# A change to a kernel

A Trainium2 kernel in Tile for eight cores. Each change is traced through the code before it is run; then its result is given, and at the end why.

## The reference

~~~python
import numpy as np
import jax
import jax.numpy as jnp
def _softmax(x, axis=-1):
    return jax.nn.softmax(x, axis=axis)
def _gelu(x):
    return jax.nn.gelu(x, approximate=True)
def _silu(x):
    return jax.nn.silu(x)
def _sigmoid(x):
    return jax.nn.sigmoid(x)
def _layernorm(x, axis=-1, eps=1e-5):
    m = jnp.mean(x, axis=axis, keepdims=True)
    v = jnp.var(x, axis=axis, keepdims=True)
    return (x - m) / jnp.sqrt(v + eps)
def _scatter_add(tgt, idx, src, axis=0):
    return tgt.at[idx].add(src)
def _segment_sum(src, seg, n):
    return jax.ops.segment_sum(src, seg, n)
kernel_name = 'mk_adj_resnorm_d1_adj_256_13a3ee'
def setup_float32(seed: int = 0):
    np.random.seed(seed)
    _w = jnp.asarray
    def _rec_inputs():
        import jax
        import jax.numpy as jnp
        _gk = jax.random.key(0)
        x = 7.22e-05 + 1 * jax.random.normal(jax.random.fold_in(_gk, 1), (8, 4096, 256), jnp.float32)
        _w = (1.0 + jnp.arange(4096, dtype=jnp.float32)) ** -0.5
        _w = _w / _w.mean()
        _pij = jnp.clip(0.00195312 * _w[:, None] * _w[None, :], 0.0, 1.0)
        _a = jax.random.uniform(jax.random.fold_in(_gk, 2), (4096, 4096)) < _pij
        _a = jnp.logical_or(_a, jnp.swapaxes(_a, -1, -2))
        _a = jnp.logical_or(_a, jnp.eye(4096, dtype=bool))
        _af = _a.astype(jnp.float32)
        _af = _af * jax.random.uniform(jax.random.fold_in(_gk, 3), (4096, 4096), jnp.float32, 0.05, 0.119748)
        adj = _af
        return x, adj
    x, adj = _rec_inputs()
    def _L0_gnn_setup():
        import jax, jax.numpy as jnp
        import numpy as np
        B, N, F_IN, F_OUT = (8, 4096, 256, 256)
        key = jax.random.key(0)
        k1, k2, k3 = jax.random.split(key, 3)
        H = jax.random.normal(k1, (B, N, F_IN), dtype=jnp.float32)
        W = jax.random.normal(k2, (F_IN, F_OUT), dtype=jnp.float32) * (1.0 / np.sqrt(F_IN))
        A = jax.random.normal(k3, (N, N), dtype=jnp.float32) * (1.414 * np.sqrt(2.0 / (N + N)))
        return {'H': H, 'W': W, 'A': A}
    _L0_gnn_all = _L0_gnn_setup()
    _L0_gnn_in = {k: v for k, v in _L0_gnn_all.items() if k in ('W', )}
    del _L0_gnn_all
    return {
        "x": x,
        "adj": adj,
        "L0_gnn_W": _L0_gnn_in["W"],
    }
def reference_float32(x, adj, L0_gnn_W):
    import jax
    import jax.numpy as jnp
    def _L0_gnn_ref(H, W, A):
        import jax, jax.numpy as jnp
        import numpy as np
        B, N, F_IN, F_OUT = (8, 4096, 256, 256)
        HW = jnp.einsum('bnf,fo->bno', H, W)
        A_norm = jax.nn.relu((A + A.T) * 0.5)
        D = jnp.sum(A_norm, axis=1)
        D_safe = jnp.where(D > 0, D, 1.0)
        d_inv_sqrt = jnp.where(D > 0, D_safe ** (-0.5), 0.0)
        DAD = d_inv_sqrt[:, None] * A_norm * d_inv_sqrt[None, :]
        L_norm = jnp.eye(N, dtype=H.dtype) - DAD
        out = jnp.einsum('nm,bmo->bno', L_norm, HW)
        return jax.nn.relu(out)
    x = _layernorm(x + _L0_gnn_ref(x, L0_gnn_W, adj), axis=-1)
    return x
def setup_inputs():
    return {k: jnp.asarray(v).astype(jnp.bfloat16) for k, v in setup_float32(0).items()}
def reference(**inputs):
    out = reference_float32(**{k: v.astype(jnp.float32) for k, v in inputs.items()})
    return jax.tree.map(lambda v: v.astype(jnp.bfloat16), out)
~~~

## The kernel

This version passes the check below.

~~~python
from concourse import bass, mybir
from concourse.libnrt import PhysicalAddress, get_dma_mask_from_physical, logical_to_physical_core_id
from concourse.masks import make_identity
ACT = mybir.ActivationFunctionType
ALU = mybir.AluOpType
F32 = mybir.dt.float32
BF16 = mybir.dt.bfloat16
B, N, F = 8, 4096, 256
P = 128
G = 8
SL = N // G
J = SL // P
BP = B // 2
GROUPS = [list(range(8))]
def input_shard_spec():
    return {"x": (None, ("core_a", "core_b", "hbm"), None)}
def kernel(tc, ins, outs):
    nc = tc.nc
    x, adj, w, out = ins["x"], ins["adj"], ins["L0_gnn_W"], outs[0]
    pid = nc.partition_id()
    from contextlib import ExitStack, contextmanager
    with ExitStack() as ctx:
        const = ctx.enter_context(tc.tile_pool(name="const", bufs=1))
        big = ctx.enter_context(tc.tile_pool(name="big", bufs=1))
        ident = const.tile([P, P], BF16, name="ident")
        make_identity(nc, ident[:])
        wt = const.tile([P, 2, F], BF16, name="wt")
        nc.sync.dma_start(out=wt[:], in_=w.rearrange("(c p) o -> p c o", p=P))
        xo = big.tile([P, B, J, F], BF16, name="xo")
        def load_x(bp):
            nc.sync.dma_start(
                out=xo[:, 2 * bp:2 * bp + 2].rearrange("p b j f -> p b (j f)"),
                in_=x[2 * bp:2 * bp + 2].rearrange("b (p j) f -> p b (j f)", j=J),
            )
        load_x(0)
        load_x(1)
        eps = const.tile([P, 1], F32, name="eps")
        nc.vector.memset(eps[:], 1e-5)
        warm = const.tile([P, 1], F32, name="warm")
        nc.scalar.activation(warm[:], eps[:], ACT.Sqrt)
        ones = const.tile([P, J], BF16, name="ones")
        nc.vector.memset(ones[:], 1.0)
        zeros = const.tile([P, P], BF16, name="zeros")
        nc.vector.memset(zeros[:], 0.0)
        S = big.tile([P, G * J, SL], BF16, name="S")
        hown = [big.tile([P, J, 2 * F], BF16, name=f"hown{bp}") for bp in range(BP)]
        blk = [big.tile([P, 2, G, 2 * F], BF16, name=f"blk{n}") for n in range(4)]
        S1 = big.tile([P, G, 2, 2 * P], BF16, name="S1")
        S2 = big.tile([P, G, 2, 2 * P], BF16, name="S2")
        S4 = big.tile([P, G, 2, 2 * P], BF16, name="S4")
        Sv = S[:].rearrange("p (g j) n -> p g j n", g=G)
        A11, A12 = Sv[:, :, 0:2, 0:2 * P], Sv[:, :, 2:4, 0:2 * P]
        A21, A22 = Sv[:, :, 0:2, 2 * P:4 * P], Sv[:, :, 2:4, 2 * P:4 * P]
        def row_combos(g):
            nc.vector.tensor_tensor(out=S1[:, g], in0=A21[:, g], in1=A22[:, g], op=ALU.add)
            nc.vector.tensor_tensor(out=S2[:, g], in0=S1[:, g], in1=A11[:, g], op=ALU.subtract)
            nc.vector.tensor_tensor(out=S4[:, g], in0=A12[:, g], in1=S2[:, g], op=ALU.subtract)
            nc.vector.tensor_tensor(out=A21[:, g], in0=A11[:, g], in1=A21[:, g], op=ALU.subtract)
        hsp = ctx.enter_context(tc.tile_pool(name="hsp", bufs=4))
        slab = ctx.enter_context(tc.tile_pool(name="slab", bufs=8))
        dsum = const.tile([P, J], F32, name="dsum")
        dinv = const.tile([P, J], F32, name="dinv")
        dneg = const.tile([P, J], F32, name="dneg")
        def project(bp, pools):
            xtp, pst, psa = pools
            for j2 in range(J // 2):
                xt = xtp.tile([P, 2, 2, 2, P], BF16, name="xt")
                for jj in range(2):
                    pt = pst.tile([P, 2, 2, P], BF16, name="pt")
                    for b in range(2):
                        for c in range(2):
                            nc.tensor.transpose(
                                pt[:, b, c],
                                xo[:, 2 * bp + b, 2 * j2 + jj, c * P:(c + 1) * P],
                                ident[:])
                    nc.scalar.copy(xt[:, jj], pt[:])
                for jj in range(2):
                    ph = psa.tile([P, 2 * F], F32, name="pa")
                    for b in range(2):
                        for c in range(2):
                            nc.tensor.matmul(
                                ph[:, b * F:(b + 1) * F], lhsT=xt[:, jj, b, c],
                                rhs=wt[:, c], start=c == 0, stop=c == 1)
                    if jj:
                        nc.vector.tensor_copy(hown[bp][:, 2 * j2 + jj], ph[:])
                    else:
                        nc.scalar.copy(hown[bp][:, 2 * j2 + jj], ph[:])
        psm0 = ctx.enter_context(tc.tile_pool(name="psm0", bufs=1, space=bass.MemoryType.PSUM))
        with ExitStack() as st:
            stage = st.enter_context(tc.tile_pool(name="stage", bufs=4, reuse_waits="tile"))
            xtp = st.enter_context(tc.tile_pool(name="xtp", reuse_waits="tile", bufs=2))
            pst = st.enter_context(tc.tile_pool(name="pst", reuse_waits="tile", bufs=2, space=bass.MemoryType.PSUM))
            psa = st.enter_context(tc.tile_pool(name="psa", reuse_waits="tile", bufs=3, space=bass.MemoryType.PSUM))
            psd = st.enter_context(tc.tile_pool(name="psd", reuse_waits="tile", bufs=1, space=bass.MemoryType.PSUM))
            pools = (xtp, pst, psa)
            arow = adj[bass.ds(pid * SL, SL), :].rearrange("(p i) (g m) -> g p i m", i=J, g=G)
            acol = adj[:, bass.ds(pid * SL, SL)].rearrange("(g p j) n -> g p j n", g=G, j=J)
            ars, acs = [], []
            with tc.manual_schedule(engines={mybir.EngineType.SP}):
                for g in range(G):
                    ar = stage.tile([P, J, SL], BF16, name="ar")
                    ac = stage.tile([P, J, SL], BF16, name="ac")
                    nc.sync.dma_start(out=ac[:], in_=acol[g])
                    nc.sync.dma_start(out=ar[:], in_=arow[g])
                    ars.append(ar)
                    acs.append(ac)
                load_x(2)
                load_x(3)
            dps = psd.tile([P, J], F32, name="dps")
            nc.tensor.matmul(dps[:], lhsT=zeros[:], rhs=ones[:], start=True, stop=False)
            def degree(k):
                for i in range(J):
                    nc.tensor.matmul(dps[:, i:i + 1], lhsT=S[:, k, i * P:(i + 1) * P], rhs=ones[:, 0:1],
                                     start=False, stop=k == G * J - 1 and i == J - 1)
            LAG = 3
            project(0, pools)
            project(1, pools)
            for g in range(G):
                for j in range(J):
                    pa = psa.tile([P, SL], F32, name="pa")
                    nc.tensor.matmul(pa[:], lhsT=ident[:],
                                     rhs=acs[g][:, j].rearrange("m (p i) -> m i p", i=J),
                                     start=True, stop=False)
                    for i in range(J):
                        nc.tensor.matmul(
                            pa[:, i * P:(i + 1) * P],
                            lhsT=ars[g][:, i].rearrange("n (p j) -> n j p", j=J)[:, j],
                            rhs=ident[:], start=False, stop=i == J - 1)
                    k = g * J + j
                    if j < 3:
                        nc.scalar.activation(S[:, k], pa[:], ACT.Relu)
                    else:
                        nc.vector.tensor_scalar(S[:, k], pa[:], 0.0, None, op0=ALU.max)
                    if k >= LAG:
                        degree(k - LAG)
                if g:
                    row_combos(g - 1)
            for k in range(G * J - LAG, G * J):
                degree(k)
            def gather(quads):
                with tc.collective(replica_groups=GROUPS, shared_outs=[t[:] for _, _, t in quads],
                                   sems=2 * len(quads)) as cc:
                    incs = []
                    for q, (bp, half, t) in enumerate(quads):
                        for jj in range(2):
                            j = 2 * half + jj
                            hs = hsp.tile([P, 2 * F], BF16, name="hs")
                            nc.vector.tensor_scalar(hs[:], hown[bp][:, j], dinv[:, j:j + 1], None,
                                                    op0=ALU.mult)
                            incs.append(cc.remote_dma_broadcast_einops(
                                t[:, jj], hs[:], remote_sem=cc.sems[2 * q + jj],
                                repeat="R p f -> S p R f"))
                    for q, (bp, half, t) in enumerate(quads):
                        for jj in range(2):
                            cc.wait_inc(cc.sems[2 * q + jj], incs[2 * q + jj], acquire=[t[:, jj]])
            with tc.high_priority():
                nc.vector.tensor_copy(dsum[:], dps[:])
                nc.vector.scalar_tensor_tensor(dsum[:], dsum[:], 0.0, dsum[:], op0=ALU.is_le, op1=ALU.add)
                nc.vector.reciprocal(dsum[:], dsum[:])
                nc.scalar.activation(dinv[:], dsum[:], ACT.Sqrt)
                gather([(0, 0, blk[0]), (0, 1, blk[1]), (1, 0, blk[2]), (1, 1, blk[3])])
            nc.vector.tensor_scalar(dneg[:], dinv[:], -1.0, None, op0=ALU.mult)
            row_combos(G - 1)
            project(2, pools)
            project(3, pools)
        late = ctx.enter_context(tc.tile_pool(name="late", bufs=1))
        work = ctx.enter_context(tc.tile_pool(name="work", bufs=3))
        small = ctx.enter_context(tc.tile_pool(name="small", bufs=4))
        psm = ctx.enter_context(tc.tile_pool(name="psm", bufs=6, space=bass.MemoryType.PSUM))
        X = late.tile([P, 2, G, 2 * F], BF16, name="X")
        FULL = (0, 2 * F)
        def product(a, t, pool, by_half=False, parts=((0, FULL), (1, FULL))):
            tiles = [pool.tile([P, 2 * F], F32, name=f"pm{n}" if pool is psm0 else "pm") for n in range(len(parts))]
            steps = [(n, jj) for n in range(len(parts)) for jj in range(2)]
            if by_half:
                steps.sort(key=lambda s: s[1])
            for n, jj in steps:
                i, (lo, hi) = parts[n]
                for g in range(G):
                    nc.tensor.matmul(
                        tiles[n][:, lo:hi], lhsT=a[:, g, jj, i * P:(i + 1) * P], rhs=t[:, jj, g, lo:hi],
                        start=jj == 0 and g == 0, stop=jj == 1 and g == G - 1)
            return tiles
        def combine(dst, a, b, op, *halves):
            for jj, gh in halves:
                s = slice(gh * G // 2, (gh + 1) * G // 2)
                nc.vector.tensor_tensor(out=dst[:, jj, s], in0=a[:, jj, s], in1=b[:, jj, s], op=op)
        def scaled_add(dst, pm, row, add):
            nc.vector.scalar_tensor_tensor(dst, pm, dneg[:, row:row + 1], add, op0=ALU.mult, op1=ALU.add)
        class Piece:
            def __init__(self, pm, row, add, bp, bs, on_act=True):
                self.pm, self.row, self.add, self.bp, self.bs = pm, row, add, bp, bs
                self.on_act = on_act
                nb = self.nb = len(bs)
                c = slice(bs[0] * F, (bs[-1] + 1) * F)
                self.y = y = work.tile([P, 2, F], F32, name="y")
                self.o = slab.tile([P, nb, F], BF16, name="o")
                self.rs = rs = small.tile([P, 2], F32, name="rs")
                scaled_add(y[:, :nb].rearrange("p b f -> p (b f)"), pm[:, c], row, add[:, c])
                if on_act:
                    self.mu = mu = small.tile([P, 2], F32, name="mu")
                    sq = small.tile([P, 2], F32, name="sq")
                    for b in range(nb):
                        nc.vector.scalar_tensor_tensor(
                            y[:, b], y[:, b], 0.0, xo[:, 2 * bp + bs[b], row],
                            op0=ALU.max, op1=ALU.add, accum_out=mu[:, b:b + 1])
                    nc.vector.tensor_scalar(mu[:, :nb], mu[:, :nb], -1.0 / F, None, op0=ALU.mult)
                    for b in range(nb):
                        nc.scalar.activation(self.o[:, b], y[:, b], ACT.Square, bias=mu[:, b:b + 1],
                                             accum_out=sq[:, b:b + 1])
                    nc.scalar.activation(rs[:, :nb], sq[:, :nb], ACT.Sqrt, bias=eps[:], scale=1.0 / F)
                    return
                nc.vector.scalar_tensor_tensor(
                    y[:, :nb], y[:, :nb], 0.0, xo[:, 2 * bp + bs[0]:2 * bp + bs[-1] + 1, row],
                    op0=ALU.max, op1=ALU.add)
                st = small.tile([P, 2, 6], F32, name="st")
                self.mv = mv = small.tile([P, 2, 2], F32, name="mv")
                for b in range(nb):
                    nc.vector.bn_stats(st[:, b], y[:, b])
                for b in range(nb):
                    nc.vector.bn_aggr(mv[:, b], st[:, b])
                nc.scalar.activation(rs[:, :nb], mv[:, :nb, 1], ACT.Sqrt, bias=eps[:])
            def normalise(self):
                nb, rs, o, y = self.nb, self.rs, self.o, self.y
                nc.vector.reciprocal(rs[:, :nb], rs[:, :nb])
                if not self.on_act:
                    for b in range(nb):
                        nc.vector.tensor_scalar(o[:, b], y[:, b], self.mv[:, b, 0:1], rs[:, b:b + 1],
                                                op0=ALU.subtract, op1=ALU.mult)
                    return
                ms = small.tile([P, 2], F32, name="ms")
                nc.vector.tensor_tensor(out=ms[:, :nb], in0=self.mu[:, :nb], in1=rs[:, :nb], op=ALU.mult)
                for b in range(nb):
                    nc.scalar.activation(o[:, b], y[:, b], ACT.Identity, bias=ms[:, b:b + 1], scale=rs[:, b:b + 1])
        names = iter(range(100))
        @contextmanager
        def outputs(shapes, room=None):
            if room is None:
                lands = [nc.dram_tensor(f"land{next(names)}", [G, P, nb, F], BF16) for nb in shapes]
                shared = [t[:] for t in lands]
                lands = [t[:].rearrange("r p b f -> p r b f") for t in lands]
            else:
                flat = room[:].rearrange("p j g o -> p (j g o)")
                ends = [sum(shapes[:n]) * G * F for n in range(len(shapes) + 1)]
                lands = [flat[:, lo:hi].rearrange("p (r b f) -> p r b f", r=G, f=F)
                         for lo, hi in zip(ends, ends[1:])]
                shared = [flat[:, :ends[-1]]]
            with tc.collective(replica_groups=GROUPS, shared_outs=shared, sems=len(lands),
                               stream="out", alternate_barrier_sems=True) as cc:
                yield cc, iter(zip(lands, cc.sems)), room is None
        def send(target, piece):
            o, row, bp, bs = piece.o, piece.row, piece.bp, piece.bs
            cc, free, in_dram = target
            slots, sem = next(free)
            for arm in tc.SwitchCoreId([mybir.EngineType.Pool], n=256):
                rank = arm.logical % 8
                if rank == 0:
                    cc.wait_entry_barrier(synchronizes=[slots])
                    total = 0
                    for r in range(1, 8):
                        src = logical_to_physical_core_id(arm.logical + r, arm.node_id_4, trn_type="TRN2")
                        total += bin(get_dma_mask_from_physical(src, arm.pa.phys)).count("1")
                    cc.wait_inc(sem, total, acquire=[slots[:, 1:G]])
                else:
                    dst = logical_to_physical_core_id(arm.logical - rank, arm.node_id_4, trn_type="TRN2")
                    pa = PhysicalAddress.from_phys(dst)
                    cc.remote_dma(
                        slots[:, rank].rearrange("p b f -> p (b f)"), o[:].rearrange("p b f -> p (b f)"),
                        remote_sem=sem, pid=pa.pnc, routing_id=pa.rid,
                        dma_engine_mask=get_dma_mask_from_physical(arm.pa.phys, dst))
            dst = out[2 * bp + bs[0]:2 * bp + bs[-1] + 1].rearrange("b (q i) f -> q b i f", i=J)[:, :, row]
            nc.sync.dma_start(out=dst[:P], in_=o[:], cond=pid == 0)
            if in_dram:
                nc.sync.dma_start(out=dst[P:], in_=slots[:, 1:G].rearrange("p r b f -> (r p) b f"), cond=pid == 0)
            else:
                for n in range(len(bs)):
                    nc.sync.dma_start(out=dst[P:, n].rearrange("(r p) f -> p r f", p=P), in_=slots[:, 1:G, n],
                                      cond=pid == 0)
        both = (0, 1)
        ALL = ((0, 0), (0, 1), (1, 0), (1, 1))
        def absorb(pm, i, *qs):
            for q, row in qs:
                scaled_add(q[i][:], pm[i][:], row + i, q[i][:])
        def unit(u):
            L, R = 2 * u, 2 * u + 1
            B11, B21, B12, B22, T = (blk[0], blk[1], blk[2], blk[3], X) if u == 0 else (blk[0], blk[3], X, blk[2], blk[1])
            Q11, Q12, Q21, Q22 = [[late.tile([P, 2 * F], F32, name=f"q{n}{i}") for i in range(2)] for n in range(4)]
            room = lambda t: None if u == 0 else t
            P1 = product(A11, B11, psm0, by_half=u == 0)
            for i in range(2):
                scaled_add(Q11[i][:], P1[i][:], i, hown[L][:, i])
                scaled_add(Q12[i][:], P1[i][:], i, hown[R][:, i])
                scaled_add(Q21[i][:], P1[i][:], 2 + i, hown[L][:, 2 + i])
                scaled_add(Q22[i][:], P1[i][:], 2 + i, hown[R][:, 2 + i])
            P2 = product(A12, B21, psm)
            combine(T, B12, B11, ALU.subtract, *ALL[:2])
            c0 = Piece(P2[0], 0, Q11[0], L, both)
            combine(T, B12, B11, ALU.subtract, *ALL[2:])
            c0.normalise()
            c1 = Piece(P2[1], 1, Q11[1], L, both)
            with outputs((2, 2), room(B11)) as target:
                send(target, c0)
                c1.normalise()
                send(target, c1)
            P5 = product(S1, T, psm)
            combine(B12, B22, B12, ALU.subtract, *ALL[:2])
            absorb(P5, 0, (Q22, 2), (Q12, 0))
            combine(B12, B22, B12, ALU.subtract, *ALL[2:])
            absorb(P5, 1, (Q22, 2), (Q12, 0))
            P3 = product(S4, B22, psm)
            combine(T, B22, T, ALU.subtract, *ALL)
            absorb(P3, 0, (Q12, 0))
            if u == 0:
                gather([(2, 0, B11), (2, 1, B22)])
            combine(B21, B21, T, ALU.subtract, *ALL[:3])
            absorb(P3, 1, (Q12, 0))
            combine(B21, B21, T, ALU.subtract, *ALL[3:])
            P6 = product(S2, T, psm)
            c0 = Piece(P6[0], 0, Q12[0], R, both)
            absorb(P6, 0, (Q22, 2), (Q21, 2))
            c0.normalise()
            c1 = Piece(P6[1], 1, Q12[1], R, both)
            absorb(P6, 1, (Q22, 2), (Q21, 2))
            with outputs((2, 2), room(B22)) as target:
                send(target, c0)
                c1.normalise()
                send(target, c1)
            P7 = product(A21, B12, psm)
            c0 = Piece(P7[0], 2, Q22[0], R, both)
            absorb(P7, 0, (Q21, 2))
            c0.normalise()
            c1 = Piece(P7[1], 3, Q22[1], R, both)
            absorb(P7, 1, (Q21, 2))
            if u == 0:
                c1.normalise()
                gather([(3, 0, T), (3, 1, B12)])
                P4 = product(A22, B21, psm)
                d0 = Piece(P4[0], 2, Q21[0], L, both)
                d0.normalise()
                d1 = Piece(P4[1], 3, Q21[1], L, both)
                d1.normalise()
                with outputs((2, 2, 2, 2)) as target:
                    for piece in (c0, c1, d0, d1):
                        send(target, piece)
            else:
                with outputs((2, 2), T) as target:
                    send(target, c0)
                    c1.normalise()
                    send(target, c1)
                P4 = product(A22, B21, psm, parts=((0, FULL), (1, (0, F)), (1, (F, 2 * F))))
                with outputs((2, 1, 1), B12) as target:
                    d0 = Piece(P4[0], 2, Q21[0], L, both, on_act=False)
                    d0.normalise()
                    send(target, d0)
                    d1 = Piece(P4[1], 3, Q21[1], L, (0,), on_act=False)
                    d1.normalise()
                    send(target, d1)
                    d2 = Piece(P4[2], 3, Q21[1], L, (1,), on_act=False)
                    d2.normalise()
                    send(target, d2)
        with tc.manual_schedule(engines={mybir.EngineType.DVE}):
            unit(0)
            unit(1)
~~~

## The check

Each version is built for the chip and then run in the instruction-level simulator with its race detector on. The run must end, and the outputs must be finite and agree with the reference within bounds. A version can fail by a data race, a semaphore race, a deadlock, NaN or inf, wrong values, a read of memory that it has not written, or a refusal by the build. The simulator fills memory that was never written with NaN and refuses most reads of bytes that still belong to an earlier tile. Tile gives a tile its slot at its first write; tiles of one tag take their slots in the order in which the code first writes them, while other ready work may be reordered; a deadlock over slots is found when the kernel is built.

## Change 1, to the kernel above

~~~diff
--- before.py
+++ after.py
@@ -61,34 +61,37 @@
         dsum = const.tile([P, J], F32, name="dsum")
         dinv = const.tile([P, J], F32, name="dinv")
         dneg = const.tile([P, J], F32, name="dneg")
-        def project(bp, pools):
+        def project(bps, pools, dve_share):
             xtp, pst, psa = pools
-            for j2 in range(J // 2):
-                xt = xtp.tile([P, 2, 2, 2, P], BF16, name="xt")
-                for jj in range(2):
-                    pt = pst.tile([P, 2, 2, P], BF16, name="pt")
-                    for b in range(2):
-                        for c in range(2):
-                            nc.tensor.transpose(
-                                pt[:, b, c],
-                                xo[:, 2 * bp + b, 2 * j2 + jj, c * P:(c + 1) * P],
-                                ident[:])
-                    nc.scalar.copy(xt[:, jj], pt[:])
-                for jj in range(2):
-                    ph = psa.tile([P, 2 * F], F32, name="pa")
-                    for b in range(2):
-                        for c in range(2):
-                            nc.tensor.matmul(
-                                ph[:, b * F:(b + 1) * F], lhsT=xt[:, jj, b, c],
-                                rhs=wt[:, c], start=c == 0, stop=c == 1)
-                    if jj:
-                        nc.vector.tensor_copy(hown[bp][:, 2 * j2 + jj], ph[:])
-                    else:
-                        nc.scalar.copy(hown[bp][:, 2 * j2 + jj], ph[:])
+            todo = [(bp, j) for bp in bps for j in range(J)]
+            xts = []
+            def turn(bp, j):
+                pt = pst.tile([P, 2, 2, P], BF16, name="pt")
+                for b in range(2):
+                    for c in range(2):
+                        nc.tensor.transpose(pt[:, b, c], xo[:, 2 * bp + b, j, c * P:(c + 1) * P], ident[:])
+                xt = xtp.tile([P, 2, 2, P], BF16, name="xt")
+                nc.scalar.copy(xt[:], pt[:])
+                xts.append(xt)
+            def multiply(n, bp, j):
+                ph = psa.tile([P, 2 * F], F32, name="pa")
+                for b in range(2):
+                    for c in range(2):
+                        nc.tensor.matmul(ph[:, b * F:(b + 1) * F], lhsT=xts[n][:, b, c],
+                                         rhs=wt[:, c], start=c == 0, stop=c == 1)
+                if n % 4 < dve_share:
+                    nc.vector.tensor_copy(hown[bp][:, j], ph[:])
+                else:
+                    nc.scalar.copy(hown[bp][:, j], ph[:])
+            for n in range(len(todo) + 2):
+                if n < len(todo):
+                    turn(*todo[n])
+                if n >= 2:
+                    multiply(n - 2, *todo[n - 2])
         psm0 = ctx.enter_context(tc.tile_pool(name="psm0", bufs=1, space=bass.MemoryType.PSUM))
         with ExitStack() as st:
             stage = st.enter_context(tc.tile_pool(name="stage", bufs=4, reuse_waits="tile"))
-            xtp = st.enter_context(tc.tile_pool(name="xtp", reuse_waits="tile", bufs=2))
+            xtp = st.enter_context(tc.tile_pool(name="xtp", reuse_waits="tile", bufs=4))
             pst = st.enter_context(tc.tile_pool(name="pst", reuse_waits="tile", bufs=2, space=bass.MemoryType.PSUM))
             psa = st.enter_context(tc.tile_pool(name="psa", reuse_waits="tile", bufs=3, space=bass.MemoryType.PSUM))
             psd = st.enter_context(tc.tile_pool(name="psd", reuse_waits="tile", bufs=1, space=bass.MemoryType.PSUM))
@@ -112,57 +115,56 @@
                 for i in range(J):
                     nc.tensor.matmul(dps[:, i:i + 1], lhsT=S[:, k, i * P:(i + 1) * P], rhs=ones[:, 0:1],
                                      start=False, stop=k == G * J - 1 and i == J - 1)
-            LAG = 3
-            project(0, pools)
-            project(1, pools)
-            for g in range(G):
-                for j in range(J):
-                    pa = psa.tile([P, SL], F32, name="pa")
-                    nc.tensor.matmul(pa[:], lhsT=ident[:],
-                                     rhs=acs[g][:, j].rearrange("m (p i) -> m i p", i=J),
-                                     start=True, stop=False)
-                    for i in range(J):
-                        nc.tensor.matmul(
-                            pa[:, i * P:(i + 1) * P],
-                            lhsT=ars[g][:, i].rearrange("n (p j) -> n j p", j=J)[:, j],
-                            rhs=ident[:], start=False, stop=i == J - 1)
-                    k = g * J + j
-                    if j < 3:
-                        nc.scalar.activation(S[:, k], pa[:], ACT.Relu)
-                    else:
-                        nc.vector.tensor_scalar(S[:, k], pa[:], 0.0, None, op0=ALU.max)
-                    if k >= LAG:
-                        degree(k - LAG)
-                if g:
-                    row_combos(g - 1)
-            for k in range(G * J - LAG, G * J):
-                degree(k)
-            def gather(quads):
-                with tc.collective(replica_groups=GROUPS, shared_outs=[t[:] for _, _, t in quads],
-                                   sems=2 * len(quads)) as cc:
-                    incs = []
-                    for q, (bp, half, t) in enumerate(quads):
-                        for jj in range(2):
-                            j = 2 * half + jj
-                            hs = hsp.tile([P, 2 * F], BF16, name="hs")
-                            nc.vector.tensor_scalar(hs[:], hown[bp][:, j], dinv[:, j:j + 1], None,
-                                                    op0=ALU.mult)
-                            incs.append(cc.remote_dma_broadcast_einops(
-                                t[:, jj], hs[:], remote_sem=cc.sems[2 * q + jj],
-                                repeat="R p f -> S p R f"))
-                    for q, (bp, half, t) in enumerate(quads):
-                        for jj in range(2):
-                            cc.wait_inc(cc.sems[2 * q + jj], incs[2 * q + jj], acquire=[t[:, jj]])
-            with tc.high_priority():
-                nc.vector.tensor_copy(dsum[:], dps[:])
-                nc.vector.scalar_tensor_tensor(dsum[:], dsum[:], 0.0, dsum[:], op0=ALU.is_le, op1=ALU.add)
-                nc.vector.reciprocal(dsum[:], dsum[:])
-                nc.scalar.activation(dinv[:], dsum[:], ACT.Sqrt)
-                gather([(0, 0, blk[0]), (0, 1, blk[1]), (1, 0, blk[2]), (1, 1, blk[3])])
-            nc.vector.tensor_scalar(dneg[:], dinv[:], -1.0, None, op0=ALU.mult)
-            row_combos(G - 1)
-            project(2, pools)
-            project(3, pools)
+            with tc.manual_schedule(engines={mybir.EngineType.DVE}):
+                LAG = 3
+                project((0, 1), pools, 4)
+                for g in range(G):
+                    if g:
+                        row_combos(g - 1)
+                    for j in range(J):
+                        pa = psa.tile([P, SL], F32, name="pa")
+                        nc.tensor.matmul(pa[:], lhsT=ident[:],
+                                         rhs=acs[g][:, j].rearrange("m (p i) -> m i p", i=J),
+                                         start=True, stop=False)
+                        for i in range(J):
+                            nc.tensor.matmul(
+                                pa[:, i * P:(i + 1) * P],
+                                lhsT=ars[g][:, i].rearrange("n (p j) -> n j p", j=J)[:, j],
+                                rhs=ident[:], start=False, stop=i == J - 1)
+                        k = g * J + j
+                        if j < 3:
+                            nc.scalar.activation(S[:, k], pa[:], ACT.Relu)
+                        else:
+                            nc.vector.tensor_scalar(S[:, k], pa[:], 0.0, None, op0=ALU.max)
+                        if k >= LAG:
+                            degree(k - LAG)
+                for k in range(G * J - LAG, G * J):
+                    degree(k)
+                def gather(quads):
+                    with tc.collective(replica_groups=GROUPS, shared_outs=[t[:] for _, _, t in quads],
+                                       sems=2 * len(quads)) as cc:
+                        incs = []
+                        for q, (bp, half, t) in enumerate(quads):
+                            for jj in range(2):
+                                j = 2 * half + jj
+                                hs = hsp.tile([P, 2 * F], BF16, name="hs")
+                                nc.vector.tensor_scalar(hs[:], hown[bp][:, j], dinv[:, j:j + 1], None,
+                                                        op0=ALU.mult)
+                                incs.append(cc.remote_dma_broadcast_einops(
+                                    t[:, jj], hs[:], remote_sem=cc.sems[2 * q + jj],
+                                    repeat="R p f -> S p R f"))
+                        for q, (bp, half, t) in enumerate(quads):
+                            for jj in range(2):
+                                cc.wait_inc(cc.sems[2 * q + jj], incs[2 * q + jj], acquire=[t[:, jj]])
+                with tc.high_priority():
+                    nc.vector.tensor_copy(dsum[:], dps[:])
+                    nc.vector.scalar_tensor_tensor(dsum[:], dsum[:], 0.0, dsum[:], op0=ALU.is_le, op1=ALU.add)
+                    nc.vector.reciprocal(dsum[:], dsum[:])
+                    nc.scalar.activation(dinv[:], dsum[:], ACT.Sqrt)
+                    gather([(0, 0, blk[0]), (0, 1, blk[1]), (1, 0, blk[2]), (1, 1, blk[3])])
+                nc.vector.tensor_scalar(dneg[:], dinv[:], -1.0, None, op0=ALU.mult)
+                row_combos(G - 1)
+                project((2, 3), pools, 2)
         late = ctx.enter_context(tc.tile_pool(name="late", bufs=1))
         work = ctx.enter_context(tc.tile_pool(name="work", bufs=3))
         small = ctx.enter_context(tc.tile_pool(name="small", bufs=4))
~~~

### Trace

1. The hunks in order:
 - `project(bps, pools, dve_share)` replaces `project(bp, pools)`. It has `turn` (tags `pt`, `xt`), `multiply` (tag `pa`, writes `hown`), and a lag of two trips. The copy engine is picked by `n % 4 < dve_share`.
 - `xtp` goes from 2 to 4 buffers, and `xt` shrinks from [P,2,2,2,P] to [P,2,2,P].
 - The adjacency loop, `gather`, the degree arithmetic and the tail move inside `tc.manual_schedule(engines={DVE})`.
 - `row_combos(g - 1)` moves from after the j loop of group g to before it.
 - The two calls become `project((0, 1), pools, 4)` and `project((2, 3), pools, 2)`.

2. Space. The old `xt` took 2·2·2·128·2 = 2048 bytes, twice, so 4096. The new one takes 1024 bytes, four times, so 4096. PSUM is `psm0` 2 tiles (`pm0`, `pm1`), `pst` 2, `psa` 3, `psd` 1, which is 8 banks as before. No growth.

3. Slots in `project`. With two values of bp, `todo` has 8 entries and n runs 0..9.
 - Trips 0 and 1 turn only.
 - Trip 2 turns 2 and multiplies 0.
 - Trip 7 turns 7 and multiplies 5.
 - Trips 8 and 9 multiply 6 and 7.
 
 Can `xt` run out? When turn(n) writes, tiles n-1 and n-2 still await multiply, so three are live against four slots. `pt` dies at its copy and has two slots. `pa` dies at its copy and has three. `xts` is local to the call and is indexed by n-2, which lies in 0..7 and is already appended. Every `hown[bp][:, j]` is written once per pair, so no gather reads an unwritten part.

4. Operand legality. `nc.vector.tensor_copy(hown..., ph[:])` reads fp32 PSUM and writes bf16 SBUF, and `nc.scalar.copy(xt[:], pt[:])` reads bf16 PSUM. The Trainium skill's PSUM page allows both engines any read dtype at element alignment. Within one `ph`, b=1 opens with `start` while b=0 is already finished in the same bank. That start clears bits, not data, and nothing adds to b=0 afterwards, so both halves survive.

5. Does a fixed DVE order make a cycle? The code order on DVE is: eight `hown` copies; per group, `row_combos(g-1)` then one ReLU for j=3; then `dsum`, the `hs` scalings, `dneg`, `row_combos(7)`, and four `hown` copies (n%4 of 0 and 1).
 - `row_combos(g-1)` needs the S rows of group g-1, from ACT ReLUs and a DVE ReLU that are all earlier.
 - Its write to A21 waits for matmul reads coded earlier, at most degree(4g-4).
 - `dsum` waits for `dps`, whose last degree needs S[31], written earlier.
 - The `hs` tag has 4 slots for 8 tiles. The fifth scaling waits for the first broadcast, which needs nothing later on DVE in the printed code.
 
 No edge points forwards, so no cycle shows.

6. The moved `row_combos`. Its last line is `tensor_tensor(out=A21[:, g], in0=A11[:, g], in1=A21[:, g], op=subtract)`, in place in `S`. `A21` is `Sv[:, :, 0:2, 2 * P:4 * P]`, meaning rows k = 4g and 4g+1, columns 256..511. `degree(k)` reads `S[:, k, i*P:(i+1)*P]` for i = 0..3, so i = 2 and 3 read exactly those columns. Question: are both degree reads coded before the overwrite?

7. First group, by hand. With LAG = 3, trip k issues degree(k-3).
 - Group 0: k=3 (j=3) issues degree(0). Nothing else has been issued.
 - Group 1 begins with `row_combos(0)`, which overwrites columns 256..511 of S[0] and S[1].
 - Then k=4 issues degree(1), k=5 degree(2), k=6 degree(3), k=7 degree(4).
 
 Degree(0) is safe. Degree(1) comes after the overwrite. In the old order `row_combos(0)` stood after k=7, when degrees 0 to 4 had all been coded, so both rows were read first.

8. Middle and last trips. At g=4, `row_combos(3)` rewrites rows 12 and 13. By then k=15 has issued degree(12), while degree(13) comes at k=16. At g=7, `row_combos(6)` rewrites rows 24 and 25, and degree(25) comes at k=28. The last, `row_combos(7)`, stands after the `for k in range(G * J - LAG, G * J)` loop, so row 29 is read first. Seven rows are affected: k = 1, 5, 9, 13, 17, 21, 25.

9. Is this a race, or an ordered read of the wrong data? Tile derives dependencies from code order. Degree(1) is coded after the DVE write of the same bytes, so it becomes a read after a write with a semaphore. It reads `A11 - A21` reliably. The rows with j = 2, 3 are untouched by `row_combos`, so degrees 2 and 3 stay right.

10. Effect on numbers. For columns in i = 2, 3, seven of the 32 row blocks give S[k, p] − S[k, 256+p] instead of S[k, 256+p] (and similarly for i=3). If both column blocks sum alike, the replaced blocks contribute about zero, so D falls by about 7/32, or 22%. `dinv` then rises by about 13% on average.
 - Typical nodes late in the list have about 8 neighbours plus the diagonal, so about 1.75 entries sit in the altered blocks. The change per node scatters by roughly a third of D.
 - `dinv` scales the `hs` sent to every core, and `dneg` scales the output rows, so half the nodes are wrong as senders and as receivers.
 - The DAD·HW term is about 0.3 beside unit-scale data, so errors near 0.05 to 0.1 on normalised outputs follow, far above bf16 rounding.

11. Could it become NaN? A sum at or below zero gets 1 added by `is_le`/`add`. The diagonal entry has j = i, so for i = 2, 3 it lies in unaltered rows and keeps D up. A slightly negative D becomes a little under 1. The reciprocal and square root then stay finite, unless a sum falls below −1. With entries up to about 0.24 and few of them per low-degree node, that is not expected, and high-degree nodes keep 25/32 of their sum.

12. Weighing. Slots, banks, operands and the DVE order close. The finding holds on every schedule: degree(4(g-1)+1) reads A21 after `row_combos(g-1)` has replaced it, for g = 1..7. The forecast is a run that ends with finite outputs that disagree with the reference. The remaining doubt is only whether the bounds, which are not printed, are loose enough to admit it.

Verdict before the run: it gives wrong values (chance of passing: 5 in 100).

### Result

The version gave wrong values.

~~~text
AssertionError: relative error 5.968239e-02 > 2e-2
assert 0.059682394870420145 < 0.02
~~~

## Why change 1 failed

Another version passed the same check. Against the failing version:

~~~diff
--- before.py
+++ after.py
@@ -56,8 +56,8 @@
             nc.vector.tensor_tensor(out=S2[:, g], in0=S1[:, g], in1=A11[:, g], op=ALU.subtract)
             nc.vector.tensor_tensor(out=S4[:, g], in0=A12[:, g], in1=S2[:, g], op=ALU.subtract)
             nc.vector.tensor_tensor(out=A21[:, g], in0=A11[:, g], in1=A21[:, g], op=ALU.subtract)
-        hsp = ctx.enter_context(tc.tile_pool(name="hsp", bufs=4))
-        slab = ctx.enter_context(tc.tile_pool(name="slab", bufs=8))
+        hsp = ctx.enter_context(tc.tile_pool(name="hsp", bufs=8))
+        slab = ctx.enter_context(tc.tile_pool(name="slab", bufs=6))
         dsum = const.tile([P, J], F32, name="dsum")
         dinv = const.tile([P, J], F32, name="dinv")
         dneg = const.tile([P, J], F32, name="dneg")
@@ -119,8 +119,6 @@
                 LAG = 3
                 project((0, 1), pools, 4)
                 for g in range(G):
-                    if g:
-                        row_combos(g - 1)
                     for j in range(J):
                         pa = psa.tile([P, SL], F32, name="pa")
                         nc.tensor.matmul(pa[:], lhsT=ident[:],
@@ -138,6 +136,8 @@
                             nc.vector.tensor_scalar(S[:, k], pa[:], 0.0, None, op0=ALU.max)
                         if k >= LAG:
                             degree(k - LAG)
+                        if g and j == 2:
+                            row_combos(g - 1)
                 for k in range(G * J - LAG, G * J):
                     degree(k)
                 def gather(quads):
~~~

Each `row_combos(g - 1)` ends by overwriting `A21[:, g - 1]` in place with `A11 - A21`. That covers columns 256..511 of `S` rows 4(g-1) and 4(g-1)+1. `degree(k)` must read those columns, for i = 2 and 3, while they still hold the ReLU output.

With `LAG = 3`, trip k issues `degree(k - LAG)`. The change puts `row_combos(g - 1)` before group g's first trip, when only degrees up to 4g-4 have been written in the code. Degree 4g-3 follows the overwrite, so rows 1, 5, …, 25 (seven rows) add a difference to `dps`. Dependencies follow code order, so this is an ordered read of wrong data, not a race. Half the columns get a wrong `dinv`, which scales `hs` and, negated, becomes `dneg`. The values stay finite, and the message reports 5.968239e-02 against 2e-2.

The repair deletes the early call (hunk 2) and places it after trip j == 2 of group g (hunk 3). There `degree(4g - 1)` has just been issued, so all four rows of group g-1 were read first. This is a cure. The original kernel was safe because its call followed the whole j loop, after `degree(4g)`. A chip would be harmed too: the code itself orders the overwrite first. The deciding rule comes from the code.

The trace in hindsight. Steps 6 to 8 decided it: the in-place `A21` write, the lag of three, and seven affected rows, all of which recount correctly. Step 1 miscounts: four `project` calls, not two, become the two listed. Step 10's condition that both column blocks sum alike overlooks the diagonal: in rows with j = 1 the difference adds the diagonal entries of i = 1 to the i = 3 sums on cores 0 to 6, so its 22% fall is too large there. The result settles the doubt left in step 12: the bound is 2e-2, and the measured 0.0597 lies inside step 10's rough "0.05 to 0.1". It also bears out step 11's expectation of finite outputs, which was an estimate, and step 5's finding of no cycle, since this version built and ran to a comparison.

To carry over. When a call that overwrites a buffer in place is moved inside a loop whose reader lags by several trips, list which lagged reads are already coded at the new place; an automatic dependency keeps the code's order, even when that order reads the wrong contents.
